# A change to a kernel

A Trainium2 kernel in Tile for eight cores. Each change is traced through the code before it is run; then its result is given, and at the end why.

## The inputs

From the reference program:

~~~python
kernel_name = 'mk_seq_preln_d2_jaxref_r8_9adbea'
~~~

The reference program's inputs, by name, type and shape, before any split over the cores:

~~~text
L0_attn_x: bfloat16 [8, 256, 128]
L0_attn_w_qkv: bfloat16 [384, 128]
L0_attn_w_out: bfloat16 [128, 128]
L0_ffn_w_gate_w: bfloat16 [128, 8]
L0_ffn_w_gate_b: bfloat16 [8]
L0_ffn_W1: bfloat16 [8, 128, 32]
L0_ffn_b1: bfloat16 [8, 32]
L0_ffn_W2: bfloat16 [8, 32, 128]
L0_ffn_b2: bfloat16 [8, 128]
L1_attn_w_kv_down: bfloat16 [128, 128]
L1_attn_w_kv_up: bfloat16 [128, 2048]
L1_attn_w_q: bfloat16 [128, 1024]
L1_attn_w_out: bfloat16 [1024, 128]
L1_ffn_w_in: bfloat16 [512, 128]
L1_ffn_w_out: bfloat16 [128, 256]
L1_ffn_w1: bfloat16 [512, 128]
L1_ffn_w2: bfloat16 [8, 128, 256]
L1_ffn_wg: bfloat16 [2, 128]
L1_ffn_we: bfloat16 [8, 128]
L1_ffn_gb: bfloat16 [2]
L1_ffn_eb: bfloat16 [8]
~~~

## The kernel

This version passes the check below.

~~~python
import ml_dtypes
import numpy as np
import concourse.bass as bass
import concourse.tile as tile
from concourse import bass_isa, mybir
F32 = mybir.dt.float32
BF16 = mybir.dt.bfloat16
I32 = mybir.dt.int32
ALU = mybir.AluOpType
ACT = mybir.ActivationFunctionType
AX = mybir.AxisListType
GROUPS = [list(range(8))]
NEG = -30000.0
def input_shard_spec():
    return {"L0_attn_x": (("core_a", "core_b", "hbm"), None, None)}
def _consts():
    p = np.arange(128)
    ident = np.eye(128)
    keep = (p[:, None] <= p[None, :]).astype(np.float64)
    neg = np.where(p[:, None] <= p[None, :], 0.0, -1e30)
    s = np.arange(256)
    w = np.where(s[:, None] > s[None, :], 1.0, 0.0) + np.where(s[:, None] == s[None, :], -512.0, 0.0)
    w0, w1 = w[0::2], w[1::2]
    bd = np.zeros((128, 16, 9))
    for h in range(16):
        bd[h * 8 : h * 8 + 8, h, :] = 1.0
    jm = np.zeros((128, 4))
    jm[p, (p // 8) % 4] = 1.0
    sel = np.zeros((128, 16))
    sel[p[:48], p[:48] % 16] = 1.0
    negkq = np.where(p[:, None] <= p[None, :], 0.0, NEG)
    parts = [ident, np.eye(128) - 1.0 / 128, jm, bd.reshape(128, 144), keep, neg, w0, w1, negkq, sel]
    names = ["ident", "cen", "jm", "bd", "keep", "neg", "w0", "w1", "negkq", "sel"]
    offs, o = {}, 0
    for n, a in zip(names, parts):
        offs[n] = (o, a.shape[1])
        o += a.shape[1]
    return np.concatenate(parts, 1).astype(ml_dtypes.bfloat16), offs
def bc(ap, axis, n):
    a = ap.unsqueeze(axis)
    shape = list(a.shape)
    shape[axis] = n
    return a.broadcast_to(shape)
def kernel(tc: tile.TileContext, ins: dict, outs: list) -> None:
    nc = tc.nc
    out = outs[0]
    cdata, offs = _consts()
    V, S, P, T = nc.vector, nc.scalar, nc.gpsimd, nc.tensor
    with (
        tc.sbuf_pool(name="cst", bufs=1) as cst,
        tc.sbuf_pool(name="act", bufs=1) as sb,
        tc.sbuf_pool(name="work", bufs=2) as wk,
        tc.psum_pool(name="ps", bufs=5) as psp,
        tc.psum_pool(name="px", bufs=1) as pxp,
        tc.psum_pool(name="pt", bufs=2) as ptp,
    ):
        def ps(shape, name, dtype=F32):
            return psp.tile(shape, dtype, name=name, tag="ps")
        def psx(shape, name, dtype=F32):
            return pxp.tile(shape, dtype, name=name, tag="px")
        def pst(shape, name, dtype=F32):
            return ptp.tile(shape, dtype, name=name, tag="pt")
        def mm(o, l, r, start=True, stop=True):
            return T.matmul(o, l, r, start=start, stop=stop, skip_group_check=True)
        def load(eng, name, shape, src):
            t = cst.tile(shape, BF16, name=name)
            eng.dma_start(out=t[:], in_=src)
            return t
        wz = cst.tile([128, 256], BF16, name="wz")
        V.memset(wz[:], 1.0)
        wps = []
        def warm(n):
            for _ in range(n):
                mm(wps[-1][:, 0:256], wz[:, 0:128], wz[:])
        blk = lambda a: a.rearrange("(i p) d -> p i d", p=128)
        xb = load(nc.sync, "xb", [128, 2, 128], ins["L0_attn_x"][0, :, :].rearrange("(p i) d -> p i d", i=2))
        cc_dram = nc.inline_tensor(cdata, name="kconsts")
        cb = cst.tile([128, cdata.shape[1]], BF16, name="cb")
        c1 = offs["keep"][0]
        nc.scalar.dma_start(out=cb[:, 0:c1], in_=cc_dram[:, 0:c1])
        wqkv = load(nc.sync, "wqkv", [128, 3, 128], blk(ins["L0_attn_w_qkv"][:, :]))
        nc.scalar.dma_start(out=cb[:, c1:], in_=cc_dram[:, c1:])
        wo0 = load(nc.sync, "wo0", [128, 128], ins["L0_attn_w_out"][:, :])
        wdn = load(nc.sync, "wdn", [128, 128], ins["L1_attn_w_kv_down"][:, :])
        wq = load(nc.sync, "wq", [128, 1024], ins["L1_attn_w_q"][:, :])
        wup = load(nc.sync, "wup", [128, 2048], ins["L1_attn_w_kv_up"][:, :])
        wg0 = load(nc.gpsimd, "wg0", [128, 8], ins["L0_ffn_w_gate_w"][:, :])
        gb0 = load(nc.gpsimd, "gb0", [128, 8], ins["L0_ffn_w_gate_b"][:].unsqueeze(0).broadcast_to([128, 8]))
        w1e = load(nc.gpsimd, "w1e", [128, 8, 32], ins["L0_ffn_W1"][:, :, :].rearrange("e d h -> d e h"))
        w2e = load(nc.gpsimd, "w2e", [128, 2, 128], blk(ins["L0_ffn_W2"][:, :, :].flatten_outer_dims()))
        b1b = load(nc.gpsimd, "b1b", [128, 2], ins["L0_ffn_b1"][:, :].flatten().rearrange("(j p) -> p j", p=128))
        b2e = load(nc.gpsimd, "b2e", [8, 128], ins["L0_ffn_b2"][:, :])
        wo1 = load(nc.sync, "wo1", [128, 8, 128], blk(ins["L1_attn_w_out"][:, :]))
        win = cst.tile([128, 8, 128], BF16, name="win")
        nc.sync.dma_start(out=win[:, 0:4], in_=blk(ins["L1_ffn_w_in"][:, :]))
        nc.sync.dma_start(out=win[:, 4:8], in_=blk(ins["L1_ffn_w1"][:, :]))
        wof = load(nc.sync, "wof", [128, 256], ins["L1_ffn_w_out"][:, :])
        w2f = load(nc.sync, "w2f", [128, 8, 256], ins["L1_ffn_w2"][:, :, :].rearrange("e d h -> d e h"))
        wge = cst.tile([10, 128], BF16, name="wge")
        nc.gpsimd.dma_start(out=wge[0:2], in_=ins["L1_ffn_wg"][:, :])
        nc.gpsimd.dma_start(out=wge[2:10], in_=ins["L1_ffn_we"][:, :])
        b10 = cst.tile([128, 10], BF16, name="b10")
        nc.gpsimd.dma_start(out=b10[:, 0:2], in_=ins["L1_ffn_gb"][:].unsqueeze(0).broadcast_to([128, 2]))
        nc.gpsimd.dma_start(out=b10[:, 2:10], in_=ins["L1_ffn_eb"][:].unsqueeze(0).broadcast_to([128, 8]))
        def c(name):
            o, n = offs[name]
            return cb[:, o : o + n]
        ident = c("ident")
        RSQRT, EXP = "abs_reciprocal_sqrt_and_small", "exp_and_others"
        S.preload_act_table_set(RSQRT)
        eps = cst.tile([128, 1], F32, name="eps")
        V.memset(eps[:], 1e-5)
        ENG = {mybir.EngineType.PE, mybir.EngineType.DVE, mybir.EngineType.Activation, mybir.EngineType.Pool}
        ones = cst.tile([128, 1], BF16, name="ones")
        V.memset(ones[:], 1.0)
        ones32 = cst.tile([128, 1], F32, name="ones32")
        V.memset(ones32[:], 1.0)
        ident32 = cst.tile([128, 128], F32, name="ident32")
        jm = cst.tile([128, 4], F32, name="jm")
        def transposes(dst, srcs, eng, nrow=128):
            n = len(srcs)
            pt = pst([128, 8, 128], "ptr", BF16)
            for i, s_ in enumerate(srcs):
                T.transpose(pt[:, i, 0:nrow], s_, ident[0:nrow, 0:nrow])
            if eng is S:
                S.copy(dst, pt[:, 0:n, 0:nrow])
            else:
                eng.tensor_copy(dst, pt[:, 0:n, 0:nrow])
        def ln_tiles(nm):
            return [sb.tile([128, 2, k], F32, name=n + nm) for n, k in (("st", 6), ("mv", 2), ("rs", 1))]
        def ln_stats(xf, tiles):
            st, mv, rs = tiles
            for i in (0, 1):
                V.bn_stats(st[:, i, :], xf[i])
            for i in range(2):
                V.bn_aggr(mv[:, i, :], st[:, i, :])
            S.activation(rs[:], mv[:, :, 1:2], ACT.Abs_reciprocal_sqrt, bias=eps[:])
        def residual(x, xp, tiles):
            st, mv, rs = tiles
            for i in range(2):
                V.bn_stats(st[:, i, :], xp[i][:])
                S.copy(x[:, i, :], xp[i][:])
            for i in range(2):
                V.bn_aggr(mv[:, i, :], st[:, i, :])
            S.activation(rs[:], mv[:, :, 1:2], ACT.Abs_reciprocal_sqrt, bias=eps[:])
        def ln_xn(xf, tiles, between=None):
            st, mv, rs = tiles
            xn = wk.tile([128, 2, 128], BF16, name="xn")
            for i in range(2):
                V.tensor_scalar(xn[:, i, :], xf[:, i, :], mv[:, i, 0:1], rs[:, i], ALU.subtract, ALU.mult)
                if between and i == 0:
                    between()
            return xn
        def ln_T(xn, nm, split=True):
            xnT = sb.tile([128, 256], BF16, name="xnT_" + nm)
            xnTv = xnT[:].rearrange("d (p i) -> d i p", i=2)
            pts = [ps([128, 128], "ptx", BF16) for i in range(2)]
            for i in range(2):
                T.transpose(pts[i][:], xn[:, i, :], ident)
            for i in range(2):
                if split is None or (i == 1 and split):
                    S.copy(xnTv[:, i, :], pts[i][:])
                else:
                    V.tensor_copy(xnTv[:, i, :], pts[i][:])
            return xnT
        def raw_logits(xf, x32, lp, w32, W):
            xp = ps([128, 2, 128], "xTp")
            for i in range(2):
                T.transpose(xp[:, i, :], xf[:, i, :], ident32[:])
            S.copy(x32[:], xp[:])
            warm(W)
            for i in range(2):
                mm(lp[:, i, :], x32[:, i, :], w32, i == 0)
        P.tensor_copy(ident32[:], ident)
        b1f = cst.tile([128, 2], F32, name="b1f")
        va = sb.tile([128, 2, 16, 65], BF16, name="va")
        P.memset(va[:, :, :, 64:65], 1.0)
        v1 = sb.tile([128, 2, 16, 9], BF16, name="v1")
        P.memset(v1[:, :, :, 8:9], 1.0)
        wqkvT = cst.tile([128, 3, 128], BF16, name="wqkvT")
        wdo = cst.tile([128, 2, 128], BF16, name="wdo")
        wdT, wo0T = wdo[:, 0], wdo[:, 1]
        wqT = cst.tile([128, 8, 128], BF16, name="wqT")
        wdkT = cst.tile([128, 8, 128], BF16, name="wdkT")
        am = cst.tile([128, 8, 2, 128], BF16, name="am")
        winT = cst.tile([128, 8, 128], BF16, name="winT")
        wofT = cst.tile([128, 2, 128], BF16, name="wofT")
        w2T = cst.tile([128, 2, 8, 128], BF16, name="w2T")
        wgeT = cst.tile([128, 10], BF16, name="wgeT")
        wgec = cst.tile([128, 11], F32, name="wgec")
        b11 = cst.tile([128, 11], F32, name="b11")
        wp_w2 = []
        x2h = sb.tile([128, 2, 2, 128], BF16, name="x2h")
        def split_hi_lo(h, x):
            P.tensor_copy(h[:, 0], x[:])
            P.tensor_tensor(h[:, 1], x[:], h[:, 0], ALU.subtract)
        latT = cst.tile([128, 256], BF16, name="latT")
        wgc = cst.tile([128, 8], F32, name="wgc")
        with tc.manual_schedule(engines=ENG):
            V.tensor_copy(jm[:], c("jm"))
            wps.append(psx([128, 512], "warm"))
            warm(13)
            wq_pt = pst([128, 3, 128], "ptr3", BF16)
            for i in range(3):
                T.transpose(wq_pt[:, i, :], wqkv[:, i, :], ident)
            warm(3)
            lna = ln_tiles("a0")
            ln_stats([xb[:, 0, :], xb[:, 1, :]], lna)
            S.preload_act_table_set(EXP)
            V.tensor_copy(wqkvT[:], wq_pt[:, 0:3, :])
            xn = ln_xn(xb, lna)
            xnT = ln_T(xn, "a0")
            warm(3)
            qk_ps = ps([128, 2, 256], "qkps")
            for j in (1, 0):
                mm(qk_ps[:, j, :], wqkvT[:, j, :], xnT[:])
            kv_ps = ps([128, 2, 2, 128], "kvps")
            for i in range(2):
                mm(kv_ps[:, i], xnT[:, i * 128 : i * 128 + 128], wqkvT[:, 1:3, :])
            phiT = sb.tile([128, 2, 256], BF16, name="phiT")
            qx = sb.tile([128, 4, 256], BF16, name="qx")
            eqk = sb.tile([128, 2, 256], BF16, name="eqk")
            rq = sb.tile([128, 256], F32, name="rq")
            phik = sb.tile([128, 128], BF16, name="phik")
            ekk = sb.tile([128, 128], BF16, name="ekk")
            S.activation(eqk[:, 1, :], qk_ps[:, 1, :], ACT.Exp)
            S.activation(rq[:], qk_ps[:, 0, :], ACT.Relu, scale=-1.0)
            S.activation(eqk[:, 0, :], rq[:], ACT.Exp, scale=-1.0)
            S.activation(rq[:, 0:128], kv_ps[:, 0, 0, :], ACT.Relu, scale=-1.0)
            S.activation(ekk[:], rq[:, 0:128], ACT.Exp, scale=-1.0)
            V.tensor_scalar(eqk[:, 1, :], eqk[:, 1, :], 1.0, None, ALU.min)
            for j in (1, 0):
                V.scalar_tensor_tensor(phiT[:, j, :], qk_ps[:, j, :], 0.0, eqk[:, j, :], ALU.max, ALU.add)
            pt_wd = pst([128, 2, 128], "ptw", BF16)
            T.transpose(pt_wd[:, 0, :], wdn[:], ident)
            T.transpose(pt_wd[:, 1, :], wo0[:], ident)
            pt_wq = pst([128, 8, 128], "ptq", BF16)
            for j in range(8):
                T.transpose(pt_wq[:, j, :], wq[:, 128 * j : 128 * j + 128], ident)
            for j in range(4):
                if j == 3:
                    S.activation(qx[:, j, :], phiT[:, 0, :], ACT.Copy, scale=jm[:, j : j + 1])
                else:
                    V.tensor_scalar(qx[:, j, :], phiT[:, 0, :], jm[:, j : j + 1], None, ALU.mult)
            V.scalar_tensor_tensor(phik[:], kv_ps[:, 0, 0, :], 0.0, ekk[:], ALU.max, ALU.add)
            S.copy(wdo[:], pt_wd[:])
            S.copy(v1[:, :, :, 0:8], kv_ps[:, :, 1, :].rearrange("p i (h e) -> p i h e", e=8))
            at0 = sb.tile([128, 2, 16, 128], BF16, name="at0")
            keep = c("keep")
            def wdk(j, alloc=pst):
                wp = alloc([128, 4, 128], "wdkps")
                for u in range(4):
                    mm(wp[:, u, :], wup[:, 128 * (4 * j + u) : 128 * (4 * j + u) + 128], wdT)
                return wp
            def score(i, g):
                sp = ps([128, 4, 128], "scps")
                r = slice(32 * g, 32 * g + 32)
                mm(sp[:], phiT[r, 1, i * 128 : i * 128 + 128], qx[r, :, i * 128 : i * 128 + 128])
                return sp
            def masked(i, g, sp, how):
                dst = at0[:, i, 4 * g : 4 * g + 4, :]
                if how == "V":
                    V.tensor_tensor(dst, sp[:], bc(keep, 1, 4), ALU.mult)
                elif how == "M":
                    mm(sp[:], ident, bc(c("neg"), 1, 4), False, True)
                    S.activation(dst, sp[:], ACT.Relu)
                else:
                    S.copy(dst, sp[:])
                    P.affine_select(dst, dst, pattern=[[0, 4], [1, 128]], compare_op=ALU.is_ge, fill=0.0, base=0, channel_multiplier=-1)
            warm(5)
            u01, u00, u03, u02, u11 = score(0, 1), score(0, 0), score(0, 3), score(0, 2), score(1, 1)
            masked(0, 1, u01, "P")
            masked(0, 0, u00, "V")
            masked(0, 3, u03, "P")
            masked(0, 2, u02, "V")
            masked(1, 1, u11, "P")
            u13, u10 = score(1, 3), score(1, 0)
            masked(1, 3, u13, "M")
            u12 = score(1, 2)
            masked(1, 0, u10, "V")
            masked(1, 2, u12, "V")
            P.tensor_copy(b1f[:], b1b[:])
            P.tensor_copy(b11[:, 0:10], b10[:])
            P.tensor_tensor(b11[:, 10:11], b11[:, 1:2], b11[:, 0:1], ALU.subtract)
            s_ps = ps([128, 144], "sps")
            mm(s_ps[:], phik[:], v1[:, 0].rearrange("p h e -> p (h e)"))
            sbd = sb.tile([128, 144], BF16, name="sbd")
            V.tensor_tensor(sbd[:], s_ps[:], c("bd"), ALU.mult)
            oT = sb.tile([128, 256], BF16, name="oT")
            den = sb.tile([128, 2, 16], F32, name="den")
            o0 = sb.tile([128, 2, 16, 8], BF16, name="o0")
            def numer(i):
                nps = ps([128, 16, 9], "nps")
                for k, g in enumerate((0, 1, 2, 3) if i == 0 else (1, 3, 0, 2)):
                    for h in range(4 * g, 4 * g + 4):
                        mm(nps[:, h, :], at0[:, i, h, :], v1[:, i, h, :], k == 0 and h == 4 * g, i == 0)
                if i == 1:
                    mm(nps[:].rearrange("p h e -> p (h e)"), phiT[:, 0, 128:256], sbd[:], False, True)
                return nps
            def norm(i, nps):
                V.tensor_scalar(den[:, i], nps[:, :, 8], 1e-6, None, ALU.max)
                V.reciprocal(den[:, i], den[:, i])
                V.tensor_tensor(o0[:, i], nps[:, :, 0:8], bc(den[:, i], 2, 8), ALU.mult)
                pt = ps([128, 128], "pto", BF16)
                T.transpose(pt[:], o0[:, i].rearrange("p h e -> p (h e)"), ident)
                return pt
            def amul(par, j):
                wp = pst([128, 4, 128], "amps")
                b = 64 * par
                for u in range(4):
                    mm(wp[:, u, :], wqT[b : b + 64, 4 * j + u, :], wdkT[b : b + 64, 4 * j + u, :])
                return am[:, 4 * j : 4 * j + 4, par, :], wp[:]
            def am_copy(prod, lo=0, hi=4, eng=S):
                dst, wp = prod
                if eng is S:
                    S.activation(dst[:, lo:hi], wp[:, lo:hi], ACT.Copy, scale=0.125)
                else:
                    V.tensor_scalar(dst[:, lo:hi], wp[:, lo:hi], 0.125, None, ALU.mult)
            n0 = numer(0)
            wpk = [wdk(0)]
            S.copy(wdkT[:, 0:4, :], wpk[0][:])
            n1 = numer(1)
            gp = ps([128, 8], "gp")
            mm(gp[:], c("cen"), wg0[:])
            S.copy(wqT[:], pt_wq[:])
            S.copy(wgc[:], gp[:])
            S.preload_act_table_set(RSQRT)
            warm(2)
            wpk.append(wdk(1, ps))
            pt0 = norm(0, n0)
            pt1 = norm(1, n1)
            V.tensor_copy(oT[:, 0:128], pt0[:])
            V.tensor_copy(wdkT[:, 4:6, :], wpk[1][:, 0:2])
            V.tensor_copy(oT[:, 128:256], pt1[:])
            V.tensor_copy(wdkT[:, 6:8, :], wpk[1][:, 2:4])
            x1p = [ps([128, 128], "op0") for i in range(2)]
            for i in range(2):
                mm(x1p[i][:], ident, xb[:, i, :], True, False)
            for i in range(2):
                mm(x1p[i][:], oT[:, i::2], wo0T, False, True)
            x1 = sb.tile([128, 2, 128], F32, name="x1")
            lnb = ln_tiles("f0")
            residual(x1, x1p, lnb)
            S.preload_act_table_set("gelu_and_others")
            x32 = sb.tile([128, 2, 128], F32, name="x32_f0")
            warm(4)
            xTp = ps([128, 2, 128], "xTp")
            for i in range(2):
                T.transpose(xTp[:, i, :], x1[:, i, :], ident32[:])
            am00 = amul(0, 0)
            am10 = amul(1, 0)
            x1h = sb.tile([128, 2, 2, 128], BF16, name="x1h")
            split_hi_lo(x1h, x1)
            xn = ln_xn(x1, lnb, lambda: V.tensor_copy(x32[:], xTp[:]))
            am_copy(am00, 0, 2, V)
            warm(1)
            lp = ps([128, 2, 8], "lgp")
            for i in range(2):
                mm(lp[:, i, :], x32[:, i, :], wgc[:], i == 0)
            xnT = ln_T(xn, "f0", None)
            vv = ps([128, 2, 256], "vv")
            v8 = ps([8, 256], "v8")
            x2p = [ps([128, 128], "f0ps") for i in range(2)]
            def expert_ident():
                for i in range(2):
                    for k in range(2):
                        mm(x2p[i][:], ident, x1h[:, k, i, :], k == 0, False)
            expert_ident()
            h_ps = ps([128, 2, 256], "hps")
            for j in range(2):
                mm(h_ps[:, j, :], w1e[:, 4 * j : 4 * j + 4, :].rearrange("p e h -> p (e h)"), xnT[:])
            am_copy(am00, 2, 4)
            rs = lnb[2]
            lg = sb.tile([128, 2, 8], F32, name="lg")
            top = sb.tile([128, 2, 8], F32, name="top")
            un = sb.tile([128, 2, 8], BF16, name="un")
            for i in range(2):
                V.scalar_tensor_tensor(lg[:, i, :], lp[:, i, :], rs[:, i], gb0[:], ALU.mult, ALU.add)
            for i in range(2):
                V.max(top[:, i, :], lg[:, i, :])
            unx = sb.tile([128, 2, 8, 32], BF16, name="unx")
            for i in (1, 0):
                V.tensor_scalar(un[:, i, :], lg[:, i, :], top[:, i, 1:2], None, ALU.is_lt)
                (P if i else V).tensor_copy(unx[:, i], bc(un[:, i], 2, 32))
            lga = sb.tile([128, 9, 16], F32, name="lga")
            with tc.collective(replica_groups=GROUPS, shared_outs=[lga[:, 0:8, :]], sems=1) as cc:
                (recv,) = cc.sems
                inc = cc.remote_dma_broadcast_einops(lga[:, 0:8, :], lg[:].rearrange("p a b -> p (a b)"), remote_sem=recv, repeat="R p f -> S p R f")
                cc.wait_inc(recv, inc, acquire=[lga[:, 0:8, :]])
            hg = sb.tile([128, 2, 256], BF16, name="hg")
            hm = sb.tile([128, 2, 256], BF16, name="hm")
            sel8 = sb.tile([8, 256], BF16, name="sel8")
            flag = sb.tile([1, 1], F32, name="flag")
            few = sb.tile([1, 8], F32, name="few")
            x2 = sb.tile([128, 2, 128], F32, name="x2")
            lnc = ln_tiles("a1")
            cnt_ps = wps[-1][0:1, 256:264]
            def selection():
                for j in range(2):
                    for i in range(2):
                        mm(vv[:, j, :], unx[:, i, 4 * j : 4 * j + 4, :].rearrange("p e h -> p (e h)"), c("w%d" % i), j == 0 and i == 0, i == 1)
            def expert_selected():
                for i in range(2):
                    mm(v8[:], un[:, i, :], c("w%d" % i), i == 0, i == 1)
                V.tensor_scalar(sel8[:], v8[:], -384.0, None, ALU.is_ge)
            def expert_mask():
                for j in range(2):
                    V.scalar_tensor_tensor(hm[:, j, :], vv[:, j, :], -384.0, hg[:, j, :], ALU.is_ge, ALU.mult)
            def expert_out():
                for i in range(2):
                    mm(x2p[i][:], sel8[:, i::2], b2e[:], False, False)
                for i in range(2):
                    mm(x2p[i][:], hm[:, 0, i::2], w2e[:, 0, :], False, False)
                for i in range(2):
                    mm(x2p[i][:], hm[:, 1, i::2], w2e[:, 1, :], False, True)
            for j in range(2):
                S.activation(hg[:, j, :], h_ps[:, j, :], ACT.Gelu, bias=b1f[:, j : j + 1])
            S.preload_act_table_set(RSQRT)
            for i in range(2):
                mm(cnt_ps, ones[:], un[:, i, :], i == 0, i == 1)
            V.tensor_scalar(few[:], cnt_ps, 128.0, None, ALU.is_lt, ALU.add, accum_out=flag[:])
            expert_selected()
            selection()
            am01 = amul(0, 1)
            am_copy(am10)
            expert_mask()
            rv = nc.values_load(flag[0:1, 0:1].bitcast(I32), min_val=0, max_val=2**31 - 1)
            expert_out()
            with tc.If(rv > 0):
                S.preload_act_table_set(EXP)
                V.tensor_copy(lga[:, 8, :], lg[:].rearrange("p i e -> p (i e)"))
                la = lga[:].rearrange("p r (i e) -> p (r i) e", e=8)
                tpa = sb.tile([128, 18, 8], F32, name="tpa")
                gz = sb.tile([128, 18, 8], F32, name="gz")
                gs = sb.tile([128, 18], F32, name="gs")
                gm = sb.tile([128, 18, 8], F32, name="gm")
                for k in range(18):
                    V.max(tpa[:, k, :], la[:, k, :])
                V.tensor_tensor(gz[:], la, tpa[:, :, 0:1].broadcast_to([128, 18, 8]), ALU.subtract)
                S.activation(gz[:], gz[:], ACT.Exp)
                V.tensor_tensor(gm[:], la, tpa[:, :, 1:2].broadcast_to([128, 18, 8]), ALU.is_ge)
                V.tensor_reduce(gs[:], gz[:], AX.X, ALU.add)
                V.reciprocal(gs[:], gs[:])
                V.tensor_tensor(gm[:], gm[:], gz[:], ALU.mult)
                V.tensor_tensor(gm[:], gm[:], bc(gs[:], 2, 8), ALU.mult)
                dsum = sb.tile([128, 16], F32, name="dsum")
                V.tensor_reduce(dsum[:], gm[:, 0:16, :].rearrange("p (r i) e -> p (i e) r", i=2), AX.X, ALU.add)
                V.tensor_scalar(dsum[:], dsum[:], 1e-6, None, ALU.add)
                V.reciprocal(dsum[:], dsum[:])
                route = sb.tile([128, 16], F32, name="route")
                V.scalar_tensor_tensor(route[:], gm[:, 16:18, :].rearrange("p i e -> p (i e)"), 8.0, dsum[:], ALU.mult, ALU.mult)
                parts = sb.tile([128, 3, 16], BF16, name="parts")
                rest = sb.tile([128, 2, 16], F32, name="rest")
                V.tensor_copy(parts[:, 0, :], route[:])
                V.tensor_tensor(rest[:, 0, :], route[:], parts[:, 0, :], ALU.subtract)
                V.tensor_copy(parts[:, 1, :], rest[:, 0, :])
                V.tensor_tensor(rest[:, 1, :], rest[:, 0, :], parts[:, 1, :], ALU.subtract)
                V.tensor_copy(parts[:, 2, :], rest[:, 1, :])
                rt_ps = h_ps[0:48, 0, 0:64].bitcast(BF16)
                T.transpose(rt_ps, parts[:].rearrange("p k c -> p (k c)"), ident)
                rT = sb.tile([48, 128], BF16, name="rT")
                V.tensor_copy(rT[:], rt_ps)
                junk = [[sb.tile([128, 256], BF16, name="junk%d%d" % (k, i)) for i in range(2)] for k in range(2)]
                rank = [sb.tile([128, 2, 4], F32, name="rank%d" % k) for k in range(2)]
                for k in range(4):
                    rb = (h_ps, vv)[k % 2]
                    es_ = (2 * (k // 2) + 4 * (k % 2), 2 * (k // 2) + 4 * (k % 2) + 1)
                    for q, e_ in enumerate(es_):
                        for i in range(2):
                            hot = c("sel")[0:48, 8 * i + e_ : 8 * i + e_ + 1].broadcast_to([48, 128])
                            mm(rb[:, q, 128 * i : 128 * i + 128], hot, rT[:], q == 0 and i == 0, True)
                    for q, e_ in enumerate(es_):
                        for i in range(2):
                            r1 = route[:, 8 * i + e_ : 8 * i + e_ + 1]
                            acc = rank[k % 2][:, i, e_ % 4 : e_ % 4 + 1]
                            if k % 2 == 0:
                                V.tensor_scalar(junk[0][i][:], rb[:, q, :], r1, None, ALU.is_gt, ALU.add, accum_out=acc)
                            else:
                                S.activation(junk[1][i][:], rb[:, q, :], ACT.Sign, bias=r1, scale=-1.0, accum_out=acc)
                V.scalar_tensor_tensor(un[:, :, 0:4], rank[0][:], 127.5, un[:, :, 0:4], ALU.is_gt, ALU.max)
                V.scalar_tensor_tensor(un[:, :, 4:8], rank[1][:], -0.5, un[:, :, 4:8], ALU.is_lt, ALU.max)
                V.tensor_copy(unx[:], bc(un[:], 3, 32))
                expert_ident()
                selection()
                expert_selected()
                expert_mask()
                expert_out()
                S.preload_act_table_set(RSQRT)
            am11 = amul(1, 1)
            residual(x2, x2p, lnc)
            am_copy(am11, 0, 2, V)
            warm(2)
            S.preload_act_table_set(EXP)
            am_copy(am01)
            warm(4)
            xn = ln_xn(x2, lnc)
            xnT = ln_T(xn, "a1", False)
            am_copy(am11, 2, 4, V)
            warm(3)
            split_hi_lo(x2h, x2)
        def w2_T(j, eng):
            transposes(w2T[:, j], [w2f[:, e_, 128 * j : 128 * j + 128] for e_ in range(8)], eng)
        gT = sb.tile([128, 16, 256], BF16, name="gT")
        e0 = sb.tile([128, 16, 256], BF16, name="e0")
        e1 = sb.tile([128, 16, 128], BF16, name="e1")
        gmm = []
        def gproj(h2, eng):
            gp_ = ps([128, 2, 256], "gps")
            for u in range(2):
                last = mm(gp_[:, u, :], am[:, h2, u, :], xnT[:])
            gmm.append(last.ins)
            if eng is S:
                S.copy(gT[:, 2 * h2 : 2 * h2 + 2, :], gp_[:])
            else:
                V.tensor_copy(gT[:, 2 * h2 : 2 * h2 + 2, :], gp_[:])
        def causal(a):
            P.affine_select(a, a, pattern=[[0, a.shape[1]], [1, 128]], compare_op=ALU.is_ge, fill=0.0, base=0, channel_multiplier=-1)
        def sc0(h2):
            p0 = ps([128, 2, 256], "t0")
            mm(p0[:], xnT[:, 0:128], gT[:, 2 * h2 : 2 * h2 + 2, :])
            S.activation(e0[:, 2 * h2 : 2 * h2 + 2, :], p0[:], ACT.Exp)
            causal(e0[:, 2 * h2 : 2 * h2 + 2, 0:128])
        exps = []
        def sc1(h4):
            p1 = psx([128, 4, 128], "t1")
            mm(p1[:], xnT[:, 128:256], gT[:, 4 * h4 : 4 * h4 + 4, 128:256])
            exps.append(S.activation(e1[:, 4 * h4 : 4 * h4 + 4, :], p1[:], ACT.Exp).ins)
            causal(e1[:, 4 * h4 : 4 * h4 + 4, :])
        def vproj(i, u):
            pv = ps([128, 8, 64], "pv")
            mm(pv[:].rearrange("p h d -> p (h d)"), latT[:, 128 * i : 128 * i + 128], wup[:, 1024 + 512 * u : 1536 + 512 * u])
            S.copy(va[:, i, 8 * u : 8 * u + 8, 0:64], pv[:])
        yb = sb.tile([128, 2, 16, 64], BF16, name="yb")
        yT = sb.tile([128, 8, 256], BF16, name="yT")
        rden = sb.tile([128, 2, 16], F32, name="rden")
        def pv_(i, h4, alloc=ps, between=None):
            yp = alloc([128, 4, 65], "yp")
            for u in range(4):
                h = 4 * h4 + u
                mm(yp[:, u, :], e0[:, h, 128 * i : 128 * i + 128], va[:, 0, h, :], u == 0, i == 0)
                if i == 1:
                    mm(yp[:, u, :], e1[:, h, :], va[:, 1, h, :], False, True)
            V.reciprocal(rden[:, i, 4 * h4 : 4 * h4 + 4], yp[:, :, 64])
            if between:
                between()
            V.tensor_tensor(yb[:, i, 4 * h4 : 4 * h4 + 4, :], yp[:, :, 0:64], bc(rden[:, i, 4 * h4 : 4 * h4 + 4], 2, 64), ALU.mult)
        def ytrans(i, w, eng):
            pt = pst([128, 4, 128], "pty", BF16)
            for j in range(4):
                T.transpose(pt[:, j, :], yb[:, i, 8 * w + 2 * j : 8 * w + 2 * j + 2, :].rearrange("p h d -> p (h d)"), ident)
            dst = yT[:, 4 * w : 4 * w + 4, 128 * i : 128 * i + 128]
            if eng is None:
                last_pt.append(pt)
            elif eng is S:
                S.copy(dst, pt[:])
            else:
                V.tensor_copy(dst, pt[:])
        x3p = [None, None]
        last_pt = []
        def ident_x2():
            for i in range(2):
                for k in range(2):
                    mm(x3p[i][:], ident, x2h[:, k, i, :], k == 0, False)
        def outproj1():
            for j in range(4):
                for i in range(2):
                    mm(x3p[i][:], yT[:, j, i::2], wo1[:, j, :], False, False)
        with tc.manual_schedule(engines=ENG):
            gp_ = [ps([128, 256], "gps") for u in range(2)]
            for u in range(2):
                mm(gp_[u][:], am[:, 0, u, :], xnT[:])
            V.tensor_copy(gT[:, 0, :], gp_[0][:])
            S.copy(gT[:, 1, :], gp_[1][:])
            lat = pst([128, 256], "lat")
            mm(lat[:], wdn[:], xnT[:])
            S.copy(latT[:], lat[:])
            gproj(1, V)
            sc0(0)
            vproj(0, 0)
            gproj(2, V)
            sc0(1)
            sc1(0)
            pt_wge = pst([128, 10], "ptwge", BF16)
            T.transpose(pt_wge[:], wge[:], ident[0:10, 0:10])
            V.tensor_copy(wgeT[:], pt_wge[:])
            gproj(3, V)
            vproj(1, 0)
            gp = pst([128, 10], "gp1")
            mm(gp[:], c("cen"), wgeT[:])
            V.tensor_copy(wgec[:, 0:10], gp[:])
            V.tensor_tensor(wgec[:, 10:11], wgec[:, 1:2], wgec[:, 0:1], ALU.subtract)
            sc0(2)
            pv_(0, 0, ps, lambda: gproj(4, V))
            sc0(3)
            pv_(1, 0, ps, lambda: gproj(5, V))
            sc1(1)
            vproj(0, 1)
            sc0(4)
            pv_(0, 1, ps, lambda: gproj(6, V))
            sc0(5)
            pv_(1, 1, ps, lambda: gproj(7, V))
            sc1(2)
            vproj(1, 1)
            sc0(6)
            pv_(0, 2, ps, lambda: ytrans(0, 0, V))
            sc0(7)
            sc1(3)
            pv_(1, 2)
            ytrans(1, 0, S)
            S.preload_act_table_set(RSQRT)
            x3p[0] = ps([128, 128], "op1")
            x3p[1] = ps([128, 128], "op1")
            ident_x2()
            pv_(0, 3)
            w2_T(0, V)
            wps.append(psx([128, 256], "warm2"))
            okd = sb.tile([128, 2, 16], F32, name="okd")
            oks = sb.tile([128, 1], F32, name="oks")
            flag2 = sb.tile([1, 1], I32, name="flag2")
            okf = okd[:].rearrange("p i h -> p (i h)")
            rdf = rden[:].rearrange("p i h -> p (i h)")
            V.tensor_scalar(okf[:, 0:28], rdf[:, 0:28], 1e20, None, ALU.is_lt)
            pv_(1, 3, ps, lambda: V.tensor_scalar(okf[:, 28:32], rdf[:, 28:32], 1e20, None, ALU.is_lt))
            V.scalar_tensor_tensor(okd[:], rden[:], 1e-30, okd[:], ALU.is_gt, ALU.mult, accum_out=oks[:])
            ytrans(0, 1, S)
            outproj1()
            pt_w2 = ps([128, 8, 128], "ptw2", BF16)
            for e_ in range(8):
                T.transpose(pt_w2[:, e_, :], w2f[:, e_, 128:256], ident)
            ok_ps = psx([1, 1], "okps")
            ytrans(1, 1, None)
            mm(ok_ps[:], oks[:], ones32[:])
            pt_win = pst([128, 8, 128], "ptwin", BF16)
            for j in range(8):
                T.transpose(pt_win[:, j, :], win[:, j, :], ident)
            S.copy(winT[:], pt_win[:])
            V.tensor_copy(yT[:, 4:8, 128:256], last_pt[0][:])
            V.tensor_scalar(flag2[:], ok_ps[:], 4095.5, None, ALU.is_lt)
            V.tensor_copy(w2T[:, 1], pt_w2[:])
        wps.append(psx([128, 256], "warm3"))
        x3 = sb.tile([128, 2, 128], F32, name="x3")
        x32f = sb.tile([128, 2, 128], F32, name="x32_f1")
        lp = ps([128, 2, 11], "lgp")
        lnf = ln_tiles("f1")
        def outproj2():
            for i in range(2):
                for j in range(4, 8):
                    mm(x3p[i][:], yT[:, j, i::2], wo1[:, j, :], False, j == 7)
        with tc.manual_schedule(engines=ENG):
            outproj2()
            rv2 = nc.values_load(flag2[0:1, 0:1], min_val=0, max_val=1)
            with tc.If(rv2 > 0):
                S.preload_act_table_set(EXP)
                s0 = sb.tile([128, 16, 256], F32, name="s0")
                s1 = sb.tile([128, 16, 128], F32, name="s1")
                m0 = sb.tile([128, 16, 256], F32, name="m0")
                m1 = sb.tile([128, 16, 128], F32, name="m1")
                for h2 in range(8):
                    p0 = ps([128, 2, 256], "r0")
                    mm(p0[:], xnT[:, 0:128], gT[:, 2 * h2 : 2 * h2 + 2, :], True, False)
                    mm(p0[:, :, 0:128], ident, bc(c("negkq"), 1, 2), False, True)
                    S.copy(s0[:, 2 * h2 : 2 * h2 + 2, :], p0[:])
                for h4 in range(4):
                    p1 = ps([128, 4, 128], "r1")
                    mm(p1[:], xnT[:, 128:256], gT[:, 4 * h4 : 4 * h4 + 4, 128:256], True, False)
                    mm(p1[:], ident, bc(c("negkq"), 1, 4), False, True)
                    V.tensor_copy(s1[:, 4 * h4 : 4 * h4 + 4, :], p1[:])
                flat = lambda t: t[:].rearrange("p a b -> p (a b)")
                P.partition_all_reduce(flat(m0), flat(s0), 128, bass_isa.ReduceOp.max)
                P.partition_all_reduce(flat(m1), flat(s1), 128, bass_isa.ReduceOp.max)
                V.tensor_tensor(m0[:, :, 128:256], m0[:, :, 128:256], m1[:], ALU.max)
                V.tensor_tensor(s0[:], s0[:], m0[:], ALU.subtract)
                V.tensor_tensor(s1[:], s1[:], m0[:, :, 128:256], ALU.subtract)
                S.activation(e0[:], s0[:], ACT.Exp)
                S.activation(e1[:], s1[:], ACT.Exp)
                for i in range(2):
                    for h4 in range(4):
                        pv_(i, h4, ps)
                    for w in range(2):
                        ytrans(i, w, V)
                ident_x2()
                outproj1()
                outproj2()
                S.preload_act_table_set(RSQRT)
            warm(3)
            residual(x3, x3p, lnf)
            xTp = ps([128, 2, 128], "xTp")
            for i in range(2):
                T.transpose(xTp[:, i, :], x3[:, i, :], ident32[:])
            warm(4)
            S.copy(x32f[:], xTp[:])
            S.preload_act_table_set("silu_and_others")
            xn = ln_xn(x3, lnf)
            xnT = ln_T(xn, "f1", False)
            for i in range(2):
                mm(lp[:, i, :], x32f[:, i, :], wgec[:], i == 0)
            rs = lnf[2]
            rl = sb.tile([128, 2, 11], F32, name="rl")
            for i in range(2):
                V.scalar_tensor_tensor(rl[:, i, :], lp[:, i, :], rs[:, i], b11[:], ALU.mult, ALU.add)
            dg = rl[:, :, 10:11]
            off = sb.tile([128, 2, 2], F32, name="off")
            V.tensor_scalar(off[:, :, 0:1], dg, 0.0, NEG, ALU.is_gt, ALU.mult)
            V.tensor_scalar(off[:, :, 1:2], dg, 0.0, NEG, ALU.is_le, ALU.mult)
            z9 = sb.tile([128, 2, 9], F32, name="z9")
            V.scalar_tensor_tensor(z9[:, :, 8], dg[:, :, 0], -1.0, dg[:, :, 0], ALU.mult, ALU.min)
            le = sb.tile([128, 2, 2, 4], F32, name="le")
            V.tensor_tensor(le[:], rl[:, :, 2:10].rearrange("p i (g k) -> p i g k", g=2), bc(off[:], 3, 4), ALU.add)
            lv = le[:].rearrange("p i g k -> p i (g k)")
            tp = sb.tile([128, 2, 8], F32, name="tp")
            for i in range(2):
                V.max(tp[:, i, :], lv[:, i, :])
            hh = sb.tile([128, 2, 2, 256], BF16, name="hh")
            ha, hb, sa = [None, None], [None, None], [None, None]
            for w in (1, 0):
                ha[w] = ps([128, 2, 256], "ha")
                hb[w] = ps([128, 2, 256], "hb")
                sa[w] = sb.tile([128, 2, 256], BF16, name="sa%d" % w)
                for u in range(2):
                    mm(ha[w][:, u, :], winT[:, 4 * w + u, :], xnT[:])
                for u in range(2):
                    mm(hb[w][:, u, :], winT[:, 4 * w + 2 + u, :], xnT[:])
            S.activation(sa[1][:], ha[1][:], ACT.Silu)
            V.tensor_tensor(hh[:, 1, 0], hb[1][:, 0], sa[1][:, 0], ALU.mult)
            V.tensor_tensor(z9[:, :, 0:8], lv, tp[:, :, 0:1].broadcast_to([128, 2, 8]), ALU.subtract)
            wse = sb.tile([128, 2, 8], F32, name="wse")
            V.tensor_tensor(wse[:], lv, tp[:, :, 1:2].broadcast_to([128, 2, 8]), ALU.is_ge)
            V.tensor_tensor(hh[:, 1, 1], hb[1][:, 1], sa[1][:, 1], ALU.mult)
            th = sb.tile([128, 2, 9], F32, name="th")
            S.activation(th[:], z9[:], ACT.Tanh, scale=-0.5)
            S.activation(sa[0][:], ha[0][:], ACT.Silu)
            dn = sb.tile([128, 2, 9], F32, name="dn")
            V.tensor_scalar(dn[:], th[:], 1.0, None, ALU.add)
            V.reciprocal(dn[:], dn[:])
            es = sb.tile([128, 2], F32, name="es")
            V.tensor_reduce(es[:], dn[:, :, 0:8], AX.X, ALU.add)
            V.scalar_tensor_tensor(wse[:], dn[:, :, 0:8], -0.5, wse[:], ALU.add, ALU.mult)
            transposes(wofT[:], [wof[:, 128 * j : 128 * j + 128] for j in range(2)], S)
            prod = sb.tile([128, 2, 8, 128], BF16, name="prod")
            yps = {}
            for i in range(2):
                for u in range(2):
                    yps[i, u] = ps([128, 4, 128], "yps")
                for j in range(2):
                    for u in range(2):
                        mm(yps[i, u][:], hh[:, 1, j, i::2], w2T[:, j, 4 * u : 4 * u + 4, :], j == 0, j == 1)
            fs = pst([128, 2, 128], "fsps")
            fp = [psx([128, 128], "f1ps"), pst([128, 128], "f1ps")]
            def prods(i):
                V.tensor_tensor(prod[:, i, 0:4, :], yps[i, 0][:], bc(wse[:, i, 0:4], 2, 128), ALU.mult)
                for e_ in range(4):
                    S.activation(prod[:, i, 4 + e_, :], yps[i, 1][:, e_, :], ACT.Copy, scale=wse[:, i, 4 + e_ : 5 + e_])
            prods(0)
            V.scalar_tensor_tensor(es[:], es[:], -4.0, dn[:, :, 8], ALU.add, ALU.mult)
            V.tensor_tensor(hh[:, 0], hb[0][:], sa[0][:], ALU.mult)
            V.reciprocal(es[:], es[:])
            prods(1)
            for e_ in range(4):
                mm(fp[0][:], ident, prod[:, 0, e_, :], e_ == 0, False)
            for i in range(2):
                for j in range(2):
                    mm(fs[:, i, :], hh[:, 0, j, i::2], wofT[:, j, :], i == 0 and j == 0, j == 1)
            V.tensor_tensor(x3[:], x3[:], fs[:], ALU.add)
            V.tensor_scalar(es[:], es[:], 0.5, None, ALU.mult)
            for e_ in range(4, 8):
                mm(fp[0][:], ident, prod[:, 0, e_, :], False, e_ == 7)
            for e_ in range(8):
                mm(fp[1][:], ident, prod[:, 1, e_, :], e_ == 0, e_ == 7)
            xo = sb.tile([128, 2, 128], BF16, name="xo")
            for i in range(2):
                V.scalar_tensor_tensor(xo[:, i, :], fp[i][:], es[:, i : i + 1], x3[:, i, :], ALU.mult, ALU.add)
        NP = 4
        W = 128 // NP
        every = [sb.tile([128, 8, 256], BF16, name="every%d" % k) for k in range(NP)]
        part = [every[k][W * k : W * k + W] for k in range(NP)]
        xf = xo[:].rearrange("p a b -> p (a b)")
        with tc.collective(replica_groups=GROUPS, shared_outs=part, sems=NP) as cc:
            incs = [
                cc.remote_dma_broadcast_einops(part[k], xf[W * k : W * k + W], remote_sem=cc.sems[k], repeat="R p f -> S p R f")
                for k in range(NP)
            ]
            for k in range(NP):
                cc.wait_inc(cc.sems[k], incs[k], acquire=[part[k]])
        ov = out[:, :, :].rearrange("b (p i) d -> p b (i d)", i=2)
        for k in range(NP):
            (nc.scalar if k % 2 else nc.sync).dma_start(out=ov[W * k : W * k + W], in_=part[k])
~~~

## The check

Each version is built for the chip and then run in the instruction-level simulator with its race detector on. The run must end, and the outputs must be finite and agree with the reference within bounds. A version can fail by a data race, a semaphore race, a deadlock, NaN or inf, wrong values, a read of memory that it has not written, or a refusal by the build. The simulator fills memory that was never written with NaN and refuses most reads of bytes that still belong to an earlier tile. Tile gives a tile its slot at its first write; tiles of one tag take their slots in the order in which the code first writes them, while other ready work may be reordered; a deadlock over slots is found when the kernel is built.

## Change 1, to the kernel above

~~~diff
--- before.py
+++ after.py
@@ -424,10 +424,13 @@
             am01 = amul(0, 1)
             am_copy(am10)
             expert_mask()
+            expert_out()
+            am11 = amul(1, 1)
+            residual(x2, x2p, lnc)
+            S.preload_act_table_set(EXP)
+            warm(2)
             rv = nc.values_load(flag[0:1, 0:1].bitcast(I32), min_val=0, max_val=2**31 - 1)
-            expert_out()
             with tc.If(rv > 0):
-                S.preload_act_table_set(EXP)
                 V.tensor_copy(lga[:, 8, :], lg[:].rearrange("p i e -> p (i e)"))
                 la = lga[:].rearrange("p r (i e) -> p (r i) e", e=8)
                 tpa = sb.tile([128, 18, 8], F32, name="tpa")
@@ -486,11 +489,9 @@
                 expert_mask()
                 expert_out()
                 S.preload_act_table_set(RSQRT)
-            am11 = amul(1, 1)
-            residual(x2, x2p, lnc)
+                residual(x2, x2p, lnc)
+                S.preload_act_table_set(EXP)
             am_copy(am11, 0, 2, V)
-            warm(2)
-            S.preload_act_table_set(EXP)
             am_copy(am01)
             warm(4)
             xn = ln_xn(x2, lnc)
@@ -498,8 +499,8 @@
             am_copy(am11, 2, 4, V)
             warm(3)
             split_hi_lo(x2h, x2)
-        def w2_T(j, eng):
-            transposes(w2T[:, j], [w2f[:, e_, 128 * j : 128 * j + 128] for e_ in range(8)], eng)
+        def w2_T(j, eng, lo, hi):
+            transposes(w2T[:, j, lo:hi], [w2f[:, e_, 128 * j : 128 * j + 128] for e_ in range(lo, hi)], eng)
         gT = sb.tile([128, 16, 256], BF16, name="gT")
         e0 = sb.tile([128, 16, 256], BF16, name="e0")
         e1 = sb.tile([128, 16, 128], BF16, name="e1")
@@ -515,17 +516,23 @@
                 V.tensor_copy(gT[:, 2 * h2 : 2 * h2 + 2, :], gp_[:])
         def causal(a):
             P.affine_select(a, a, pattern=[[0, a.shape[1]], [1, 128]], compare_op=ALU.is_ge, fill=0.0, base=0, channel_multiplier=-1)
-        def sc0(h2):
+        def sc0(h2, masked=False):
             p0 = ps([128, 2, 256], "t0")
-            mm(p0[:], xnT[:, 0:128], gT[:, 2 * h2 : 2 * h2 + 2, :])
+            mm(p0[:], xnT[:, 0:128], gT[:, 2 * h2 : 2 * h2 + 2, :], True, not masked)
+            if masked:
+                mm(p0[:, :, 0:128], ident, bc(c("neg"), 1, 2), False, True)
             S.activation(e0[:, 2 * h2 : 2 * h2 + 2, :], p0[:], ACT.Exp)
-            causal(e0[:, 2 * h2 : 2 * h2 + 2, 0:128])
+            if not masked:
+                causal(e0[:, 2 * h2 : 2 * h2 + 2, 0:128])
         exps = []
-        def sc1(h4):
+        def sc1(h4, masked=False):
             p1 = psx([128, 4, 128], "t1")
-            mm(p1[:], xnT[:, 128:256], gT[:, 4 * h4 : 4 * h4 + 4, 128:256])
+            mm(p1[:], xnT[:, 128:256], gT[:, 4 * h4 : 4 * h4 + 4, 128:256], True, not masked)
+            if masked:
+                mm(p1[:], ident, bc(c("neg"), 1, 4), False, True)
             exps.append(S.activation(e1[:, 4 * h4 : 4 * h4 + 4, :], p1[:], ACT.Exp).ins)
-            causal(e1[:, 4 * h4 : 4 * h4 + 4, :])
+            if not masked:
+                causal(e1[:, 4 * h4 : 4 * h4 + 4, :])
         def vproj(i, u):
             pv = ps([128, 8, 64], "pv")
             mm(pv[:].rearrange("p h d -> p (h d)"), latT[:, 128 * i : 128 * i + 128], wup[:, 1024 + 512 * u : 1536 + 512 * u])
@@ -592,27 +599,27 @@
             sc0(2)
             pv_(0, 0, ps, lambda: gproj(4, V))
             sc0(3)
+            sc1(1)
             pv_(1, 0, ps, lambda: gproj(5, V))
-            sc1(1)
             vproj(0, 1)
             sc0(4)
+            w2_T(0, S, 0, 4)
             pv_(0, 1, ps, lambda: gproj(6, V))
             sc0(5)
+            sc1(2)
             pv_(1, 1, ps, lambda: gproj(7, V))
-            sc1(2)
             vproj(1, 1)
             sc0(6)
+            w2_T(0, S, 4, 8)
             pv_(0, 2, ps, lambda: ytrans(0, 0, V))
-            sc0(7)
-            sc1(3)
+            sc0(7, True)
+            sc1(3, True)
             pv_(1, 2)
             ytrans(1, 0, S)
-            S.preload_act_table_set(RSQRT)
             x3p[0] = ps([128, 128], "op1")
             x3p[1] = ps([128, 128], "op1")
             ident_x2()
             pv_(0, 3)
-            w2_T(0, V)
             wps.append(psx([128, 256], "warm2"))
             okd = sb.tile([128, 2, 16], F32, name="okd")
             oks = sb.tile([128, 1], F32, name="oks")
@@ -620,20 +627,17 @@
             okf = okd[:].rearrange("p i h -> p (i h)")
             rdf = rden[:].rearrange("p i h -> p (i h)")
             V.tensor_scalar(okf[:, 0:28], rdf[:, 0:28], 1e20, None, ALU.is_lt)
+            ytrans(0, 1, S)
+            S.preload_act_table_set(RSQRT)
+            outproj1()
             pv_(1, 3, ps, lambda: V.tensor_scalar(okf[:, 28:32], rdf[:, 28:32], 1e20, None, ALU.is_lt))
             V.scalar_tensor_tensor(okd[:], rden[:], 1e-30, okd[:], ALU.is_gt, ALU.mult, accum_out=oks[:])
-            ytrans(0, 1, S)
-            outproj1()
             pt_w2 = ps([128, 8, 128], "ptw2", BF16)
             for e_ in range(8):
                 T.transpose(pt_w2[:, e_, :], w2f[:, e_, 128:256], ident)
             ok_ps = psx([1, 1], "okps")
             ytrans(1, 1, None)
             mm(ok_ps[:], oks[:], ones32[:])
-            pt_win = pst([128, 8, 128], "ptwin", BF16)
-            for j in range(8):
-                T.transpose(pt_win[:, j, :], win[:, j, :], ident)
-            S.copy(winT[:], pt_win[:])
             V.tensor_copy(yT[:, 4:8, 128:256], last_pt[0][:])
             V.tensor_scalar(flag2[:], ok_ps[:], 4095.5, None, ALU.is_lt)
             V.tensor_copy(w2T[:, 1], pt_w2[:])
@@ -648,6 +652,7 @@
                     mm(x3p[i][:], yT[:, j, i::2], wo1[:, j, :], False, j == 7)
         with tc.manual_schedule(engines=ENG):
             outproj2()
+            residual(x3, x3p, lnf)
             rv2 = nc.values_load(flag2[0:1, 0:1], min_val=0, max_val=1)
             with tc.If(rv2 > 0):
                 S.preload_act_table_set(EXP)
@@ -682,8 +687,11 @@
                 outproj1()
                 outproj2()
                 S.preload_act_table_set(RSQRT)
-            warm(3)
-            residual(x3, x3p, lnf)
+                residual(x3, x3p, lnf)
+            pt_win = pst([128, 8, 128], "ptwin", BF16)
+            for j in range(8):
+                T.transpose(pt_win[:, j, :], win[:, j, :], ident)
+            S.copy(winT[:], pt_win[:])
             xTp = ps([128, 2, 128], "xTp")
             for i in range(2):
                 T.transpose(xTp[:, i, :], x3[:, i, :], ident32[:])
~~~

### Trace

1. The hunks, in order.
- Hunk 1: `expert_out()`, `am11 = amul(1, 1)`, `residual(x2, x2p, lnc)`, the EXP preload and `warm(2)` move ahead of `rv = nc.values_load(...)`. The EXP preload inside the If goes. Touched: tags `ps` (x2p), `pt` (amps), `px` (warm); x2, lnc.
- Hunk 2: the If gains a second `residual` and an EXP preload; the old ones after it go.
- Hunk 3: `w2_T` takes `lo, hi`.
- Hunk 4: `sc0`/`sc1` gain `masked`, which adds `neg` by a matmul instead of `affine_select`.
- Hunk 5: `sc1(1)`, `sc1(2)` move up; `w2_T(0, S, ..)` splits in two and moves up; `sc0(7, True)`, `sc1(3, True)`; the RSQRT preload leaves this place.
- Hunk 6: `ytrans(0, 1, S)`, RSQRT and `outproj1()` go ahead of `pv_(1, 3)`; the `pt_win` block leaves.
- Hunk 7: `residual(x3, x3p, lnf)` goes before the second If.
- Hunk 8: the If repeats it; `warm(3)` goes; `pt_win` arrives after the If.

2. Hunk 1, slots of `pt` (two). First writes run am00, am10, am01, am11. am01 takes am00's slot, freed by `am_copy(am00, 2, 4)` and the earlier V copy of 0:2. am11 needs am10's slot, whose only reader is `am_copy(am10)`, three lines earlier. Then am01 and am11 are both live across the If. Does the If write a `pt` tile? Its transpose goes to `rt_ps = h_ps[0:48, 0, 0:64].bitcast(BF16)` and its matmuls to h_ps, vv, v8 and x2p. No third `pt` tile is wanted.

3. Slots of `ps` (five) there: vv, v8, x2p[0], x2p[1], h_ps are the five live tiles. The pre-If `residual` only reads x2p, and nothing new is allocated before the next `ln_T`. That `ln_T` follows the If, where all five have had their last access. No cycle appears.

4. Is x2p complete at the early residual? `expert_ident` starts both tiles (`k == 0`), and `expert_out` adds sel8·b2e, then the two hm terms, the last with stop. All are issued before, and Tile makes the V and S reads wait. In the If, `expert_ident()` issues with start true again, so x2p is overwritten from scratch, not added to a finished sum. The inner `residual` then rewrites st, mv, rs and x2 completely. Either path leaves one consistent x2/lnc pair for `ln_xn(x2, lnc)` and `split_hi_lo`, both after the If.

5. Could the early `warm(2)` spoil `cnt_ps = wps[-1][0:1, 256:264]`? It writes columns 0:256 with start, clearing only bits of the bank, as the Trainium skill's PSUM page states. The count was finished and its reader `few` precedes in V's program; the bank pair is tracked by Tile. The If never reads cnt_ps.

6. Tables in block 2. After gelu: RSQRT, used by the early residual; then EXP. The If starts in EXP: Exp and Sign run as before under it. It then loads RSQRT, does the inner rsqrt, and loads EXP. Both paths join in EXP, which block 3's Exp needs.

7. Hunk 3: calls are `w2_T(0, S, 0, 4)` and `w2_T(0, S, 4, 8)`. The source list has 4 entries, pt slices `pt[:, 0:4, 0:128]`, dst `w2T[:, 0, 0:4]` then `4:8`, all [128, 4, 128]. Together they cover w2T[:, 0]; w2T[:, 1] still comes from `pt_w2`. The pt tile is 8·128·2 = 2048 B, one bank. No old two-argument call remains.

8. Hunk 4, values. `neg` is 0 where p <= f and -1e30 elsewhere; keys sit on partitions, queries on the free dim. `affine_select` kept f - p >= 0: the same set. `bc(c("neg"), 1, 2)` is [128, 2, 128], matching `p0[:, :, 0:128]`; for sc1 it is [128, 4, 128]. Does the second matmul add? The first, with start, wrote all 512 columns and set their bits; the second has start False, so it adds. ident times -1e30 gives -1e30 plus zeros, so Exp gives 0, not NaN. Each query keeps its diagonal key, so the denominator stays positive. The parameter `masked` shadows the earlier function only locally.

9. Hunk 5, dependencies by number. `sc1(1)` reads gT 4..7, from gproj(2) and gproj(3): earlier. `sc1(2)` reads gT 8..11, from gproj(4) and gproj(5), inside pv_(0,0) and pv_(1,0): earlier. `sc0(7)` and `sc1(3)` need gproj(7), inside `pv_(1, 1, ...)`: earlier. pv_(1,0) needs e1 0..3 from sc1(0); pv_(1,1) needs sc1(1); pv_(1,2) needs sc1(2) and `vproj(1, 1)`: all earlier. The one `px` slot passes t1 to t1 after S's Exp, issued directly with each.

10. `pt` order in block 3: lat, ptwge, gp1, ptr, ptr, pty(0,0), pty(1,0), pty(0,1), pty(1,1). Each but the last is copied out directly after its transposes; the last is read by `V.tensor_copy(yT[:, 4:8, 128:256], last_pt[0][:])`. No write waits on a copy behind it. The new S copies run while EXP is active; the ScalarE page says copy is in every set.

11. Hunk 6. `outproj1` reads yT 0..3, from ytrans(0,0) and ytrans(1,0), both done. `ytrans(0, 1, S)` reads yb[:, 0, 8:16], from pv_(0,2) and pv_(0,3), both done. `okf[:, 0:28]` needs rden up to pv_(1,2): done. RSQRT now follows the last Exp, sc1(3). With x3p holding two `ps` slots, yp(0,3), yp(1,3) and ptw2 take the other three. `warm2` is never written, so it holds no slot against ok_ps.

12. Hunk 7. x3p finishes in `outproj2()` (j == 7). The V copies of yT 4:8 come in block 3, before. The residual uses RSQRT, still loaded. `lp` and `warm3` are unwritten at that point; the If has three free `ps` slots for r0, r1 and yp, as ptw2 is read by `V.tensor_copy(w2T[:, 1], pt_w2[:])`.

13. Hunk 8. `ident_x2()` restarts x3p in the If; outproj1 and outproj2 complete it, RSQRT is loaded, and residual rewrites x3 and lnf. `pt_win` then takes a `pt` slot after the If's ptys, all copied by V. winT is copied by S before the first `ha` matmul reads it. `warm(4)` now makes warm3's first write; fp[0] takes the `px` slot later.

14. Weighing: no fault found. The riskiest access is the If's rewrite of x2p after an early reader; `k == 0` as start in `expert_ident` and the repeated residual close it. The masked scores come second, closed by the identical keep set. The forecast is a pass, with small residual doubt about accesses split across the If.

Verdict before the run: it passes the check (chance of passing: 88 in 100).

### Result

The version passed the check.

## Why change 1 passed

A near version deadlocked:

~~~text
concourse.bass_interp.DeadlockException: Deadlock detected!
Tile pty_1063 (needed by I-974, BassTileConditionalBlock from kernel.py::660) is waiting for a slot of tag 'pt' of pool 'pt' (bufs=2); only 1 of that tag's slots is held (by ptwin_944), but this control-flow block can't start until as many are free as its body uses.
If the tiles on a line above must be live at the same time, raise bufs= for their tag or give some of them another tag.
Core 0, ins I-1159, InstTensorCopy from kernel.py::694 deadlocked waiting for instruction I-974, BassTileConditionalBlock from kernel.py::660 to start in instruction I-1159
[cut]
~~~

From that version to this one:

~~~diff
--- before.py
+++ after.py
@@ -653,7 +653,4 @@
         with tc.manual_schedule(engines=ENG):
             outproj2()
-            pt_win = pst([128, 8, 128], "ptwin", BF16)
-            for j in range(8):
-                T.transpose(pt_win[:, j, :], win[:, j, :], ident)
             residual(x3, x3p, lnf)
             rv2 = nc.values_load(flag2[0:1, 0:1], min_val=0, max_val=1)
@@ -692,6 +689,8 @@
                 S.preload_act_table_set(RSQRT)
                 residual(x3, x3p, lnf)
+            pt_win = pst([128, 8, 128], "ptwin", BF16)
+            for j in range(8):
+                T.transpose(pt_win[:, j, :], win[:, j, :], ident)
             S.copy(winT[:], pt_win[:])
-            warm(3)
             xTp = ps([128, 2, 128], "xTp")
             for i in range(2):
~~~

The tightest place is tag `pt` (bufs=2) around the second If. Its body calls `ytrans(i, w, V)` four times, and each call takes a `pt` tile. The near version's message states the rule: the block "can't start until as many are free as its body uses". Its "only 1 of that tag's slots is held (by ptwin_944)" implies that the block needed both slots.

In the near version `pt_win` was allocated and filled by the transposes before the If, while its reader `S.copy(winT[:], pt_win[:])` stood after it. The slot could be released only after that copy, the copy came after the block, and the block waited for the slot. Tile refused to start the block; the quoted instruction, an `InstTensorCopy` from line 694, is the copy to winT by the line numbers of the diff.

In this version the allocation, the eight transposes and the copy all follow the If. The last `pt` tile before the If is the one read by `V.tensor_copy(yT[:, 4:8, 128:256], last_pt[0][:])`, in the preceding scheduled block, so both slots can be free when the If starts. In the kernel before the change the copy of `pt_win` also preceded the If.

The earlier `residual(x3, x3p, lnf)` allocates no `pt` tile. The dropped `warm(3)` bears on no slot of `pt`.

On a chip. No chip run of this version is shown, and a pass in the simulator leaves that open.

The trace in hindsight. Steps 10 to 13 decided it: step 10 closes the `pt` chain before the If, and step 13 has `pt_win` take its slot "after the If's ptys". The trace never states the rule that a block needs its slots free before it starts.

Step 12's "three free `ps` slots for r0, r1 and yp" holds: `lp` is unwritten and x3p holds two of five, so three are free, and r0 is written eight times, r1 four and yp eight, rotating through them. Step 12 is false in "The V copies of yT 4:8": columns 0:128 are copied by S, in `ytrans(0, 1, S)`, and only columns 128:256 by V. Both copies stand in the preceding scheduled block, so the step's conclusion is unaffected.

The pass settles the doubt about accesses split across the If for the simulator only, on the paths that its run took.

To carry over. When a tile's allocation or its last read moves across a Tile If, count the slots of its tag that the If's body uses, and check that none needed is held by a tile that the body does not use and whose last reader stands after the If.
